# A change to a kernel

A Trainium2 kernel in raw Bass. Each change is traced through the code before it is run; then its result is given, and at the end why.

## The inputs

From the reference program:

~~~python
kernel_name = 'mk_flamingo_gated_d1_seqx_r2_4460f4'
~~~

The reference program's inputs, by name, type and shape:

~~~text
x: float32 [4, 1024, 512]
ctx_1024: float32 [4, 1024, 512]
g_xattn: float32 [1]
g_ffn: float32 [1]
L0_ffn_w_gate: float32 [1536, 512]
L0_ffn_w_up: float32 [1536, 512]
L0_ffn_w_down: float32 [512, 1536]
~~~

## The kernel

This version passes the check below. Parts that the changes do not touch are left out, as marked.

~~~python
from contextlib import ExitStack
import concourse.bass as bass
import numpy as np
from concourse import mybir
ALU = mybir.AluOpType
ACT = mybir.ActivationFunctionType
AX = mybir.AxisListType
F32 = mybir.dt.float32
F32R = mybir.dt.float32r
F16 = mybir.dt.float16
I16 = mybir.dt.int16
U16 = mybir.dt.uint16
RMAX = bass.bass_isa.ReduceOp.max
B, T, H, NH, HD, I = 4, 1024, 512, 16, 32, 1536
N = B * T
NT = N // 128
OT = I // 128
CC = H // 128
NCH = N // 512
MAGIC = 12582912.0
QMAX = 32767.0
SCALE = float(np.float32(1.0) / np.sqrt(np.float32(HD)))
NU = B * NH // 2
NPAIR = NU // 2
LEAD = 4
class Program:
    def __init__(self, nc, ctx):
        self.nc, self.ctx = nc, ctx
        self.q = {e: [] for e in ("pe", "act", "dve", "pool", "sp")}
        self.sems, self.count = {}, {}
        self.seen = {e: {} for e in self.q}
    def sem(self, name):
        if name not in self.sems:
            self.sems[name] = self.ctx.enter_context(self.nc.semaphore(name))
            self.count[name] = 0
        return self.sems[name]
    def wait(self, eng, waits):
        for t in waits:
            if t is None:
                continue
            name, value = t
            if self.seen[eng].get(name, 0) >= value:
                continue
            self.seen[eng][name] = value
            s = self.sems[name]
            self.q[eng].append(lambda e, s=s, value=value: e.wait_ge(s, value))
    def op(self, eng, fn, waits, sig=True):
        self.wait(eng, waits)
        if not sig:
            self.q[eng].append(fn)
            return None
        name = "s_" + eng
        s = self.sem(name)
        self.count[name] += 1
        self.q[eng].append(lambda e: fn(e).then_inc(s, 1))
        return (name, self.count[name])
    def dma(self, key, out, in_, *waits, eng="sp"):
        self.wait(eng, waits)
        s = self.sem("d_" + key)
        self.count["d_" + key] += 16
        self.q[eng].append(lambda e: e.dma_start(out, in_).then_inc(s, 16))
        return ("d_" + key, self.count["d_" + key])
    def barrier(self):
        now = [(n, v) for n, v in self.count.items()]
        for e in self.q:
            self.wait(e, now)
    def mm(self, o, l, r, start, stop, *w, sig=False, skip=False):
        return self.op("pe", lambda e: e.matmul(o, l, r, start=start, stop=stop, skip_group_check=skip), w, sig)
    def tr(self, o, i, ident, *w, sig=False):
        return self.op("pe", lambda e: e.transpose(o, i, ident), w, sig)
    def act(self, o, i, f, *w, scale=1.0, bias=0.0):
        return self.op("act", lambda e: e.activation(o, i, f, bias=bias, scale=scale), w)
    def tt(self, eng, o, a, b, op, *w, sig=True):
        return self.op(eng, lambda e: e.tensor_tensor(o, a, b, op), w, sig)
    def ts(self, eng, o, a, s1, s2, op0, op1, *w, sig=True):
        if op1 is None:
            return self.op(eng, lambda e: e.tensor_scalar(o, a, s1, None, op0), w, sig)
        return self.op(eng, lambda e: e.tensor_scalar(o, a, s1, s2, op0, op1), w, sig)
    def stt(self, o, a, s, b, op0, op1, *w):
        return self.op("dve", lambda e: e.scalar_tensor_tensor(o, a, s, b, op0, op1), w)
    def maxabs(self, o, i, *w):
        return self.op("dve", lambda e: e.tensor_reduce(o, i, AX.X, ALU.max, apply_absolute_value=True), w)
    def rowmax(self, o, i, *w):
        return self.op("dve", lambda e: e.tensor_reduce(o, i, AX.X, ALU.max), w)
    def rowmin(self, o, i, *w):
        return self.op("dve", lambda e: e.tensor_reduce(o, i, AX.X, ALU.min), w)
    def product_max(self, o, a, b, acc, *w):
        return self.op("dve", lambda e: e.tensor_tensor_reduce(out=o, in0=a, in1=b, scale=1.0, scalar=0.0, op0=ALU.mult,
                                                               op1=ALU.max, accum_out=acc), w)
    def recip(self, o, i, *w):
        return self.op("dve", lambda e: e.reciprocal(o, i), w)
    def copy(self, eng, o, i, *w):
        return self.op(eng, lambda e: e.tensor_copy(o, i), w)
    def fill(self, eng, o, v, *w):
        return self.op(eng, lambda e: e.memset(o, v), w)
class Arena:
    def __init__(self, nc):
        self.nc, self.at, self.end = nc, (nc.sbuf_base + 63) // 64 * 64, nc.sbuf_usable_end // 64 * 64
    def __call__(self, name, shape, dt):
        size = int(np.prod(shape[1:])) * {F32: 4, F32R: 4, F16: 2, I16: 2, U16: 2}[dt]
        t = self.nc.alloc_sbuf_tensor_at(name, shape, dt, offset=self.at)
        self.at += (size + 63) // 64 * 64
        assert self.at <= self.end, (name, self.at, self.end)
        return t
def flamingo_block_kernel(nc, x, ctx_in, gx, gf, wg, wu, wd, cos_d, sin_d, id_d, bias_d, out):
    with ExitStack() as ctx:
        P = Program(nc, ctx)
        A = Arena(nc)
# ... lines 109 to 111 left out
        def _(e):
            for f in P.q["sp"]:
                f(e)
        @block.tensor
        def _(e):
            for f in P.q["pe"]:
                f(e)
        @block.vector
        def _(e):
            for f in P.q["dve"]:
                f(e)
        @block.scalar
        def _(e):
            for f in P.q["act"]:
                f(e)
        @block.gpsimd
        def _(e):
            for f in P.q["pool"]:
                f(e)
def build(nc, ctx, P, A, x, ctx_in, gx, gf, wg, wu, wd, cos_d, sin_d, id_d, bias_d, out):
    x2_d = nc.dram_tensor("x2_scratch", (N, H), F32).ap()
    gate_d = nc.dram_tensor("gate_scratch", (OT, 128, N), F32).ap()
    up_d = nc.dram_tensor("up_scratch", (OT, 128, N), F32).ap()
    wt_d = [[nc.dram_tensor(f"wt{m}{j}_scratch", (128, OT, H), F16).ap() for j in range(2)] for m in range(3)]
# ... lines 136 to 138 left out
    out_rows = out.rearrange("b t c -> (b t) c")
    x2r = x2_d.rearrange("(b i p) c -> b p i c", b=B, p=128)
    quad = [ctx.enter_context(nc.psum_tensor(f"quad{i}", [128, 1024], F32)) for i in range(4)]
    slotb = quad[0:2]
    score = [quad[2][:, 0:512], quad[2][:, 512:1024]]
    odb = [quad[3][:, 0:512], quad[3][:, 512:1024]]
    ident = A("ident", [128, 128], F32)
    gg = A("gg", [128, 2], F32)
    tg = A("tg", [128, 2], F32)
    half = A("half", [128, 8], F32)
    mv1 = A("mv1", [128, NT, 2], F32)
# ... lines 150 to 158 left out
    mxg = A("mxg", [128, 48], F32)
    start_of_phase = A.at
    t_id = P.dma("id", ident[:, :], id_d)
    P.dma("g", gg[:, 0:1], gx.rearrange("(a n) -> a n", a=1).to_broadcast([128, 1]))
    t_g = P.dma("g", gg[:, 1:2], gf.rearrange("(a n) -> a n", a=1).to_broadcast([128, 1]))
    t_tg = P.act(tg[:, :], gg[:, :], ACT.Tanh, t_g)
    t_half = P.fill("pool", half[:, :], -0.5)
    NXL, NWL, NWQ, NP = 4, 4, 3, 3
    cos = A("cos", [128, 8, HD], F32)
    sin = A("sin", [128, 8, HD], F32)
    biasf = A("biasf", [32, T], F32)
    biasr = A("biasr", [32, T], F32R)
    ones = A("ones", [128, HD], F32)
    xg = [A(f"xg{i}", [128, 8, 128], F32) for i in range(4)]
    cg = [A(f"cg{i}", [128, 8, 128], F32) for i in range(4)]
    xn = A("xn", [128, 8, 128], F32)
    t1 = [A(f"t1{i}", [128, 8, 128], F32) for i in range(2)]
    t2 = A("t2", [128, 8, 128], F32)
    hi = [A(f"hi{i}", [128, T], F32R) for i in range(2)]
    lo = [A(f"lo{i}", [128, T], F32R) for i in range(2)]
    QA = [A(f"QA{i}", [128, 2 * T], F32R) for i in range(4)]
    KA = [A(f"KA{i}", [128, 2 * T], F32R) for i in range(4)]
    Pb = [A(f"P{i}", [128, 2, 512], F32) for i in range(NP)]
    odT = [A(f"odT{i}", [128, T], F32) for i in range(2)]
    rdn = [A(f"rdn{i}", [128, 8, 2], F32) for i in range(2)]
    x2s = [A(f"x2s{i}", [128, 8, 128], F32) for i in range(2)]
    cm = [A(f"cm{i}", [128, 16], F32) for i in range(2)]
    crow = [A(f"crow{i}", [16, 128], F32R) for i in range(2)]
    st1 = [A(f"st1{i}", [128, 6], F32) for i in range(2)]
    st2 = A("st2", [128, 8, 4, 6], F32)
    rmx = A("rmx", [128, 8, 4], F32)
    rmn = A("rmn", [128, 8, 4], F32)
    ya = [A(f"ya{i}", [128, 8], F32) for i in range(4)]
    xl = [A(f"xl{i}", [128, H], F32) for i in range(NXL)]
    wsc = A("wsc", [128, 12 * 16], F32)
    wrc = A("wrc", [128, 12 * 16], F32)
    wl = [A(f"wl{i}", [128, 512], F32) for i in range(NWL)]
    wq = [A(f"wq{i}", [128, 512], F32) for i in range(NWQ)]
    wh = [[A(f"wh{i}{j}", [128, 512], F16) for j in range(2)] for i in range(2)]
    end_of_attention = A.at
    P.dma("cs", cos[:, :, :], cos_d)
    t_cs = P.dma("cs", sin[:, :, :], sin_d)
    t_bf = P.dma("bias", biasf[:, :], bias_d)
    t_ones = P.fill("pool", ones[:, :], 1.0)
    slot_free = [None, None]
    slot_at = [0]
    def slot():
        k = slot_at[0] % 2
        slot_at[0] += 1
        return k, slotb[k]
# ... lines 209 to 212 left out
        t0 = P.tt("pool", nwt[1][:, :], nwt[0][:, :], half[:, :], ALU.pow, t, t_half)
# ... lines 214 to 219 left out
    xl_free = [None] * NXL
    st_free = [None, None]
    t_rs1 = [None] * B
    t_xl = {}
    def ln1_steps(first, last):
        a, z = 8 * first, 8 * last
        for n in range(a, z + 2):
            if n < z:
                k = n % NXL
                t_xl[n] = P.dma(f"xl{k}", xl[k][:, :], x_rows[128 * n:128 * n + 128, :], xl_free[k])
            if n >= a + 2:
                m = n - 2
                t = P.op("dve", lambda e, m=m: e.bn_stats(st1[m % 2][:, :], xl[m % NXL][:, :]), [t_xl[m], st_free[m % 2]])
                xl_free[m % NXL] = t
                st_free[m % 2] = P.op("dve", lambda e, m=m: e.bn_aggr(mv1[:, m, :], st1[m % 2][:, :]), [t])
                if m % 8 == 7:
                    t_rs1[m // 8] = rstd(mv1, rs1, m // 8, st_free[m % 2])
            yield
    wl_free = [None] * NWL
    wq_free = [None] * NWQ
    wh_free = [[None] * 2, [None] * 2]
    sc_free = [None]
    t_w = [[None] * 4 for _ in range(3)]
    n_w = [0]
    def w_tile(m, k):
        if m < 2:
            return (wg, wu)[m][128 * k:128 * k + 128, :]
        return wd[128 * (k // 3):128 * (k // 3) + 128, 512 * (k % 3):512 * (k % 3) + 512]
    def weight_steps(m):
        loaded, scaled = {}, {}
        def load(k):
            j = n_w[0] % NWL
            n_w[0] += 1
            loaded[k] = (j, P.dma(f"wl{j}", wl[j][:, :], w_tile(m, k), wl_free[j]))
# ... lines 254 to 262 left out
        t_rc = P.recip(wrc[:, :], wsc[:, :], t, sc_free[0])
# ... lines 264 to 269 left out
        yield
        t = P.ts("dve", wmx[:, 4 * m + 2:4 * m + 3], wmx[:, 4 * m + 1:4 * m + 2], 1.0 / 256.0, None, ALU.mult, None, t_mx)
        t = P.recip(wmx[:, 4 * m + 3:4 * m + 4], wmx[:, 4 * m + 2:4 * m + 3], t)
        t_sc = P.ts("dve", wsc[:, :], wsc[:, :], wmx[:, 4 * m + 3:4 * m + 4], None, ALU.mult, None, t)
        for k in range(14):
            if k + 2 < 12:
                load(k + 2)
            if k < 12:
                j, t = loaded[k]
                c = k % NWQ
                blk = wl[j][:, :].rearrange("p (b e) -> p b e", e=32)
                rb = wrc[:, 16 * k:16 * k + 16].unsqueeze(2).to_broadcast([128, 16, 32])
                sb = wsc[:, 16 * k:16 * k + 16].unsqueeze(2).to_broadcast([128, 16, 32])
                t = P.tt("dve", blk, blk, rb, ALU.mult, t, t_rc)
                t = P.ts("dve", wl[j][:, :], wl[j][:, :], MAGIC, MAGIC, ALU.add, ALU.subtract, t)
                t = P.tt("pool", wq[c][:, :].rearrange("p (b e) -> p b e", e=32), blk, sb, ALU.mult, t, t_sc, wq_free[c])
                wl_free[j] = t
                scaled[k] = t
                sc_free[0] = t
            if k >= 2:
                n = k - 2
                c, h = n % NWQ, n % 2
                s, ps = slot()
                for a in range(4):
                    tp = P.tr(ps[:, 128 * a:128 * a + 128], wq[c][:, 128 * a:128 * a + 128], ident[:, :],
                              scaled[n], slot_free[s], t_id, sig=a == 3)
                wq_free[c] = tp
# ... lines 297 to 299 left out
                for i, tw in ((0, th), (1, tl)):
                    if m < 2:
                        dst, src = wt_d[m][i][:, n, :], wh[h][i][:, :]
                    else:
                        ct, pc = n // 3, n % 3
                        dst = wt_d[m][i][:, 4 * pc:4 * pc + 4, 128 * ct:128 * ct + 128]
                        src = wh[h][i][:, :].rearrange("p (a n) -> p a n", a=4)
                    wh_free[h][i] = P.dma(f"wh{h}{i}", dst, src, tw)
                t_w[m] = wh_free[0] + wh_free[1]
            yield
    t_load = [None] * NPAIR
    xg_free = [None] * 4
    cg_free = [None] * 4
    t_rope = [[None, None] for _ in range(NPAIR)]
    xn_free = [None]
    t1_free = [None, None]
    t2_free = [None]
    hi_free = [None, None]
    def load_pair(p):
        b, g, k = p // 4, p % 4, p % 4
        c = slice(128 * g, 128 * g + 128)
        tb = P.dma(f"cg{k}", cg[k][:, :, :], cr[b, :, :, c], cg_free[k])
        ta = P.dma(f"xg{k}", xg[k][:, :, :], xr[b, :, :, c], xg_free[k])
        t_load[p] = (ta, tb)
    def normalize(p):
        b, k = p // 4, p % 4
        for i in range(8):
            n = 8 * b + i
            t = P.ts("dve", xn[:, i, :], xg[k][:, i, :], mv1[:, n, 0:1], rs1[:, n:n + 1], ALU.subtract, ALU.mult,
                     t_load[p][0], t_rs1[b], xn_free[0])
        return t
    def rope(p, w, ts_):
        src = cg[p % 4] if w else xn
        v = src[:, :, :].rearrange("p i (h d) -> p i h d", d=HD)
        o1 = t1[w][:, :, :].rearrange("p i (h d) -> p i h d", d=HD)
        o2 = t2[:, :, :].rearrange("p i (h d) -> p i h d", d=HD)
        cb = cos[:, :, :].unsqueeze(2).to_broadcast([128, 8, 4, HD])
        sb = sin[:, :, :].unsqueeze(2).to_broadcast([128, 8, 4, HD])
        ta = P.tt("pool", o1, v, cb, ALU.mult, ts_, t_cs, t1_free[w])
        P.tt("pool", o2[:, :, :, 0:16], v[:, :, :, 16:32], sb[:, :, :, 0:16], ALU.mult, t2_free[0])
        tb = P.tt("pool", o2[:, :, :, 16:32], v[:, :, :, 0:16], sb[:, :, :, 16:32], ALU.mult)
        t = P.tt("pool", t1[w][:, :, :], t1[w][:, :, :], t2[:, :, :], ALU.add, ta, tb)
        t2_free[0] = t
        if w == 0:
            xn_free[0] = tb
        t_rope[p][w] = t
    t_hl = [[None, None] for _ in range(NPAIR)]
    def transposed(p, w):
        s, ps = slot()
        for i in range(8):
            tp = P.tr(ps[:, 128 * i:128 * i + 128], t1[w][:, i, :], ident[:, :], t_rope[p][w], slot_free[s], t_id, sig=i == 7)
        t1_free[w] = tp
        th = P.act(hi[w][:, :], ps[:, :], ACT.Copy, tp, hi_free[w])
        tl = P.tt("dve", lo[w][:, :], ps[:, :], hi[w][:, :], ALU.subtract, th, hi_free[w])
        slot_free[s] = tl
        t_hl[p][w] = (th, tl)
    buf_free = [None] * 4
    t_stack = [None] * NU
    def stack(p):
        (qh, ql), (kh, kl) = t_hl[p]
        for j in range(2):
            u = 2 * p + j
            k = u % 4
            h0 = 2 * (u % 8)
            for a in range(2):
                r = slice(32 * (2 * j + a), 32 * (2 * j + a) + 32)
                c = slice(a * T, a * T + T)
                for w, dst, rows in ((0, QA[k], ((hi, qh), (hi, qh), (lo, ql))), (1, KA[k], ((hi, kh), (lo, kl), (hi, kh)))):
                    for n, (src, ts_) in enumerate(rows):
                        P.dma(f"st{k}", dst[32 * n:32 * n + 32, c].bitcast(F32), src[w][r, :].bitcast(F32), ts_, buf_free[k])
            for i in range(2):
                t = P.dma(f"st{k}", KA[k][96 + i:97 + i, :].bitcast(F32).rearrange("a (h t) -> a h t", h=2),
                          biasr[16 * i + h0:16 * i + h0 + 2, :].bitcast(F32), t_bias, *t_aux[k])
            t_stack[u] = t
        for w in range(2):
            hi_free[w] = t_stack[2 * p + 1]
    cm_free = [None, None]
    crow_free = [None, None]
    t_max = [None] * NU
    t_c = [None] * NU
    def max_step(u, s):
        qt, a = s // 2, s % 2
        k = u % 4
        sl, ps = slot()
        for c in range(2):
            tp = P.mm(ps[:, 512 * c:512 * c + 512], QA[k][0:98, a * T + 128 * qt:a * T + 128 * qt + 128],
                      KA[k][0:98, a * T + 512 * c:a * T + 512 * c + 512], True, True,
                      slot_free[sl], t_stack[u], *t_aux[k], sig=c == 1)
        t = P.rowmax(cm[u % 2][:, 8 * a + qt:8 * a + qt + 1], ps[:, :], tp, cm_free[u % 2])
        slot_free[sl] = t
        t_max[u] = t
    def row_of_maxima(u):
        k = u % 2
        sl, ps = slot()
        tp = P.mm(ps[0:16, 0:128], cm[k][:, :], ident[:, :], True, True, slot_free[sl], t_max[u], t_id, sig=True)
        cm_free[k] = tp
        t = P.act(crow[k][:, :], ps[0:16, 0:128], ACT.Copy, tp, crow_free[k], scale=-1.0)
        slot_free[sl] = t
        t_c[u] = P.dma(f"crow{k}", QA[u % 4][98:99, :].bitcast(F32).rearrange("a (n q) -> a n q", q=128),
                       crow[k][:, :].bitcast(F32), t, t_max[u])
        crow_free[k] = t_c[u]
    S_free = [None, None]
    P_free = [None] * NP
    OD_free = [None, None]
    od_out = [None, None]
    n_step = [0]
    t_od = {}
    def exp_step(u, s):
        qc, kt = s // 8, s % 8
        k = u % 4
        pb = n_step[0] % NP
        n_step[0] += 1
        te = []
        for a in range(2):
            tp = P.mm(score[a], KA[k][0:99, a * T + 128 * kt:a * T + 128 * kt + 128],
                      QA[k][0:99, a * T + 512 * qc:a * T + 512 * qc + 512], True, True,
                      S_free[a], t_c[u], sig=True)
            t = P.act(Pb[pb][:, a, :], score[a], ACT.Exp, tp, P_free[pb], scale=SCALE)
            S_free[a] = t
            te.append(t)
        if s == 15:
            buf_free[k] = tp
        return (u, qc, kt, pb, te)
    def pv_step(u, qc, kt, pb, te):
        p, j = u // 2, u % 2
        z = (2 * u + qc) % 2
        od = odb[z]
        for a in range(2):
            c = 32 * (2 * j + a)
            P.mm(od[32 * a:32 * a + 32, :], cg[p % 4][:, kt, c:c + 32], Pb[pb][:, a, :], kt == 0, kt == 7,
                 OD_free[z], *te, t_load[p][1], t_ones)
        for a in range(2):
            tp = P.mm(od[64 + 32 * a:96 + 32 * a, :], ones[:, :], Pb[pb][:, a, :], kt == 0, kt == 7, sig=a == 1)
        P_free[pb] = tp
        if kt == 7:
            if qc == 1 and j == 1:
                cg_free[p % 4] = tp
            t = P.act(odT[u % 2][:, 512 * qc:512 * qc + 512], od, ACT.Copy, tp, od_out[u % 2])
            OD_free[z] = t
            t_od[(u, qc)] = t
    x2s_free = [None, None]
    rdn_free = [None, None]
    t_x2 = {}
    t_store = [None] * NPAIR
    def post(u):
        p, j = u // 2, u % 2
        b, g, k = p // 4, p % 4, p % 4
        y = x2s[p % 2][:, :, 64 * j:64 * j + 64]
        sl, ps = slot()
        for i in range(8):
            tp = P.tr(ps[:, 128 * i:128 * i + 128], odT[u % 2][:, 128 * i:128 * i + 128], ident[:, :],
                      slot_free[sl], t_od[(u, 0)], t_od[(u, 1)], sig=i == 7)
        od_out[u % 2] = tp
        v = ps[:, :].rearrange("p (i c) -> p i c", c=128)
        t = P.recip(rdn[j][:, :, :], v[:, :, 64::32], tp, rdn_free[j])
        t = P.ts("dve", rdn[j][:, :, :], rdn[j][:, :, :], tg[:, 0:1], None, ALU.mult, None, t, t_tg)
        t = P.tt("dve", y.rearrange("p i (h d) -> p i h d", d=HD), v[:, :, 0:64].rearrange("p i (h d) -> p i h d", d=HD),
                 rdn[j][:, :, :].unsqueeze(3).to_broadcast([128, 8, 2, HD]), ALU.mult, t, x2s_free[p % 2])
        slot_free[sl] = t
        rdn_free[j] = t
        t_x2[u] = P.tt("pool", y, y, xg[k][:, :, 64 * j:64 * j + 64], ALU.add, t)
        if j == 1:
            xg_free[k] = t_x2[u]
            t_store[p] = P.dma(f"x2s{p % 2}", x2r[b, :, :, 128 * g:128 * g + 128], x2s[p % 2][:, :, :], t_x2[u - 1], t_x2[u])
    st2_free = [None]
    t_st2 = [None]
    def post_stats(p, part):
        g, y = p % 4, x2s[p % 2]
        if part < 2:
            for i in range(4 * part, 4 * part + 4):
                t = P.op("dve", lambda e, i=i: e.bn_stats(st2[:, i, g, :], y[:, i, :]), [t_x2[2 * p + 1], t_x2[2 * p], st2_free[0]])
        elif part == 2:
            t = P.rowmax(rmx[:, :, g], y[:, :, :], t_x2[2 * p + 1], st2_free[0])
        else:
            t = P.rowmin(rmn[:, :, g], y[:, :, :], t_x2[2 * p + 1], st2_free[0])
            x2s_free[p % 2] = t
        t_st2[0] = t
    t_ym = [None]
    ya_free = [None]
    def ln2(b):
        s = slice(8 * b, 8 * b + 8)
        for i in range(8):
            t = P.op("dve", lambda e, i=i: e.bn_aggr(mv2[:, 8 * b + i, :], st2[:, i, :, :].rearrange("p g s -> p (g s)")), [t_st2[0]])
        ta = P.rowmax(ya[0][:, :], rmx[:, :, :], t_st2[0], ya_free[0])
        tb = P.rowmin(ya[1][:, :], rmn[:, :, :], t_st2[0])
        st2_free[0] = tb
        tr = rstd(mv2, rs2, b, t)
        t = P.tt("dve", ya[2][:, :], ya[0][:, :], mv2[:, s, 0], ALU.subtract, ta, t)
        t = P.tt("dve", ya[3][:, :], mv2[:, s, 0], ya[1][:, :], ALU.subtract, tb)
        t = P.tt("dve", ya[0][:, :], ya[2][:, :], ya[3][:, :], ALU.max, t)
        t = P.tt("dve", ymax[:, s], ya[0][:, :], rs2[:, s], ALU.mult, t, tr)
        ya_free[0] = t
        t_ym[0] = t
    def side():
        for m in range(3):
            for _ in weight_steps(m):
                yield
                yield
    load_pair(0)
    rope(0, 1, t_load[0][1])
    for _ in ln1_steps(0, 1):
        pass
    rope(0, 0, normalize(0))
    transposed(0, 1)
    transposed(0, 0)
    t_bias = P.copy("dve", biasr[:, :], biasf[:, :], t_bf)
    t_aux = []
    for i in range(4):
        t_aux.append([P.fill("dve", QA[i][96:128, :].bitcast(F32), 1.0), P.fill("dve", KA[i][96:128, :].bitcast(F32), 1.0)])
    jobs = [ln1_steps(1, B), side()]
    def side_step():
        while jobs:
            try:
                next(jobs[0])
                return
            except StopIteration:
                jobs.pop(0)
    prev = None
    for U in range(-2, NU + 2):
        for s in range(16):
            m = U * 16 + s + 16 + LEAD
            if U % 2 == 0:
                p = (U + 4) // 2
                if p < NPAIR and s == 0:
                    load_pair(p)
                if p < NPAIR and s == 4:
                    while t_rs1[p // 4] is None:
                        side_step()
                    rope(p, 1, t_load[p][1])
                    rope(p, 0, normalize(p))
                if s == 1 and (U + 2) // 2 < NPAIR:
                    stack((U + 2) // 2)
            cur = exp_step(U, s) if 0 <= U < NU else None
            if U % 2 == 1 and s in (5, 10) and (U + 3) // 2 < NPAIR:
                transposed((U + 3) // 2, 1 if s == 5 else 0)
            if m % 16 == 1 and 0 < m // 16 <= NU:
                row_of_maxima(m // 16 - 1)
            if 0 <= m // 16 < NU:
                max_step(m // 16, m % 16)
            if prev is not None:
                pv_step(*prev)
            prev = cur
            if s == 3 and 1 <= U <= NU:
                post(U - 1)
            if U % 2 == 0 and 2 <= U <= NU:
                p = U // 2 - 1
                if s in (5, 6, 7, 8):
                    post_stats(p, s - 5)
                if s == 9 and p % 4 == 3:
                    ln2(p // 4)
            if U >= 0:
                side_step()
    while jobs:
        side_step()
    gq_at = A.end - 2 * OT * N
    gq = nc.alloc_sbuf_tensor_at("gq", [128, OT, N], I16, offset=gq_at)
    Wg = [nc.alloc_sbuf_tensor_at(f"Wg{i}", [128, OT, H], F16, offset=A.end - (2 - i) * 2 * OT * H) for i in range(2)]
    A.at = start_of_phase
    x_hi = A("x_hi", [128, CC, N], F16)
    x_lo = A("x_lo", [128, CC, N], F16)
    NEV, GW = 3, 1024
    ev = [A(f"ev{i}", [128, GW], F32) for i in range(NEV)]
    after_x = A.at
    NXF = 4
# ... lines 564 to 566 left out
    def scalar():
        k = n_qs[0]
        n_qs[0] += 1
        return qs[:, k:k + 1]
    def global_max(src, *w):
        a, b = red[2 * n_red[0]], red[2 * n_red[0] + 1]
        n_red[0] += 1
        t = P.rowmax(a[:, :], src, *w)
        t = P.op("pool", lambda e: e.partition_all_reduce(b[:, :], a[:, :], 128, RMAX), [t])
        return b, t
# ... lines 577 to 591 left out
    b0, t = global_max(ymax[:, :], t_ym[0])
# ... lines 593 to 602 left out
    def load_x(n):
        k = n % NXF
        t_xf[n] = P.dma(f"xf{k}", xf[k][:, :], x2_d[128 * n:128 * n + 128, :], xf_free[k], *end)
    def quant_x(n):
        k = n % NXF
        t = P.ts("dve", xf[k][:, :], xf[k][:, :], mv2[:, n, 0:1], rs2[:, n:n + 1], ALU.subtract, ALU.mult, t_xf[n])
        t_xt[n] = P.ts("dve", xf[k][:, :], xf[k][:, :], rx, MAGIC, ALU.mult, ALU.add, t, t_sx)
# ... lines 610 to 612 left out
        ps = quad[3][:, 512 * z:512 * z + 512]
# ... lines 614 to 616 left out
        src = ps.rearrange("p (a n) -> p a n", a=4)
# ... lines 618 to 663 left out
    A.at = after_x
    NGT, NSG = 3, 2
# ... lines 666 to 677 left out
    t_f2 = P.ts("dve", f2, sg, 1.0 / 65536.0, None, ALU.mult, None, t_sg)
    def view(n):
        return gq[:, n // 4, GW * (n % 4):GW * (n % 4) + GW]
    def load_gate(n):
        k = n % NGT
        t_gt[n] = P.dma(f"gt{k}", gt[k][:, :], gate_d[n // 4, :, GW * (n % 4):GW * (n % 4) + GW],
                        gt_free[k], t_gd[(n // 4, n % 4)], gate_done)
    def sigmoid(n, *w):
        k = n % NSG
        t = P.act(sgm[k][:, :], view(n), ACT.Sigmoid, t_gq[n], sgm_free[k], t_sg, scale=sg)
        t = P.ts("dve", sgq[k][:, :], sgm[k][:, :], 65536.0, 65535.0, ALU.mult, ALU.min, t, sgq_free[k])
        sgm_free[k] = t
        return t
# ... lines 691 to 701 left out
    def gate_b(n, r2, t_r2):
        k = n % NSG
        t = sigmoid(n)
        t = P.stt(view(n), sgq[k][:, :], r2, view(n), ALU.mult, ALU.mult, t, t_r2)
        sgq_free[k] = t
        t_gq[n] = t
    Wu_free = [gate_done, gate_done]
    t_wu = [None, None]
    def load_wu(ot):
        k = ot % 2
        for i in range(2):
            t_wu[k] = P.dma(f"Wu{k}", Wu[k][i][:, 0, :], wt_d[1][i][:, ot, :], Wu_free[k], xf_free[0], xf_free[1], xf_free[2], xf_free[3])
# ... lines 714 to 738 left out
    A.at = start_of_phase
    NUF, NUQ = 4, 2
# ... lines 741 to 748 left out
    NXR = 3
# ... lines 750 to 755 left out
    n_uf = [0]
    def load_up(key, ot, sl, w):
        k = n_uf[0] % NUF
        n_uf[0] += 1
        t_uf[key] = (k, P.dma(f"uf{k}", uf[k][:, 0:w], up_d[ot, :, sl], uf_free[k], *end))
    def load_product(n):
        load_up(n, n // 4, slice(GW * (n % 4), GW * (n % 4) + GW), GW)
# ... lines 763 to 781 left out
    def load_o(ch, ot):
        load_up((ch, ot), ot, slice(512 * ch, 512 * ch + 512), 512)
# ... lines 784 to 806 left out
    def load_xr(n):
        k = n % NXR
        t_xr[n] = P.dma(f"xr2{k}", xr2[k][:, :], x2_d[128 * n:128 * n + 128, :], xr_free[k], *end)
# ... lines 810 to 813 left out
        ps = quad[z // 2][:, 512 * (z % 2):512 * (z % 2) + 512]
        sl = slice(128 * i, 128 * i + 128)
# ... lines 816 to 838 left out
_INS = ['x', 'ctx_1024', 'g_xattn', 'g_ffn', 'L0_ffn_w_gate', 'L0_ffn_w_up', 'L0_ffn_w_down']
def constants():
    inv = (1.0 / np.float32(10000.0) ** (np.arange(0, HD, 2, dtype=np.float32) / np.float32(HD))).astype(np.float32)
    ang = np.outer(np.arange(T, dtype=np.float32), inv).astype(np.float32)
    ang = np.concatenate([ang, ang], axis=-1).astype(np.float64)
    cos, sin = np.cos(ang).astype(np.float32), np.sin(ang).astype(np.float32)
    sin[:, :HD // 2] *= -1
    tab = lambda a: np.ascontiguousarray(a.reshape(8, 128, HD).transpose(1, 0, 2))
    slope = 2.0 ** (-8.0 * np.arange(1, NH + 1) / NH)
    row = slope.astype(np.float32).astype(np.float64)[:, None] * (np.arange(T) - (T - 1))[None, :] / SCALE
    top = (row.astype(np.float32).view(np.uint32) & np.uint32(0xFFFFF000)).view(np.float32)
    rest = (row - top).astype(np.float32)
    return {"cos": tab(cos), "sin": tab(sin), "ident": np.eye(128, dtype=np.float32),
            "alibi": np.concatenate([top, rest], axis=0)}
def kernel(**inputs):
    import numpy as _np
    import concourse.bacc as _bacc
    from concourse import mybir as _mybir
    from concourse.bass_utils import run_bass_kernel_spmd as _run
    nc = _bacc.Bacc("TRN2", target_bir_lowering=False, num_devices=1)
    arrays, args = {}, []
    given = {n: _np.ascontiguousarray(inputs[n]) for n in _INS}
    for name, a in {**given, **constants()}.items():
        arrays[f"in_{name}_dram"] = a
        args.append(nc.dram_tensor(f"in_{name}_dram", a.shape, _mybir.dt.from_np(a.dtype), kind="ExternalInput").ap())
    args.append(nc.dram_tensor("out_0_dram", (B, T, H), _mybir.dt.float32, kind="ExternalOutput").ap())
    flamingo_block_kernel(nc, *args)
    r = _run(nc, [arrays], core_ids=[0])
    return r.results[0]["out_0_dram"]
~~~

## The check

Each version is built for the chip and then run in the instruction-level simulator with its race detector on. The run must end, and the outputs must be finite and agree with the reference within bounds. A version can fail by a data race, a semaphore race, a deadlock, NaN or inf, wrong values, a read of memory that it has not written, or a refusal by the build. The simulator fills memory that was never written with NaN and refuses most reads of bytes that still belong to an earlier tile.

## Change 1, to the kernel above

~~~diff
--- before.py
+++ after.py
@@ -20,9 +20,9 @@
 MAGIC = 12582912.0
 QMAX = 32767.0
 SCALE = float(np.float32(1.0) / np.sqrt(np.float32(HD)))
-NU = B * NH // 2
-NPAIR = NU // 2
-LEAD = 4
+NQ = B * NH // 4
+NHALF = 2 * NQ
+LEAD = 2
 class Program:
     def __init__(self, nc, ctx):
         self.nc, self.ctx = nc, ctx
@@ -141,7 +141,7 @@
     quad = [ctx.enter_context(nc.psum_tensor(f"quad{i}", [128, 1024], F32)) for i in range(4)]
     slotb = quad[0:2]
     score = [quad[2][:, 0:512], quad[2][:, 512:1024]]
-    odb = [quad[3][:, 0:512], quad[3][:, 512:1024]]
+    num, den = quad[3][:, 0:512], quad[3][:, 512:1024]
     ident = A("ident", [128, 128], F32)
     gg = A("gg", [128, 2], F32)
     tg = A("tg", [128, 2], F32)
@@ -163,14 +163,13 @@
     t_g = P.dma("g", gg[:, 1:2], gf.rearrange("(a n) -> a n", a=1).to_broadcast([128, 1]))
     t_tg = P.act(tg[:, :], gg[:, :], ACT.Tanh, t_g)
     t_half = P.fill("pool", half[:, :], -0.5)
-    NXL, NWL, NWQ, NP = 4, 4, 3, 3
+    NXL, NWL, NWQ, NP = 4, 3, 2, 4
     cos = A("cos", [128, 8, HD], F32)
     sin = A("sin", [128, 8, HD], F32)
-    biasf = A("biasf", [32, T], F32)
     biasr = A("biasr", [32, T], F32R)
     ones = A("ones", [128, HD], F32)
-    xg = [A(f"xg{i}", [128, 8, 128], F32) for i in range(4)]
-    cg = [A(f"cg{i}", [128, 8, 128], F32) for i in range(4)]
+    xg = [A(f"xg{i}", [128, 8, 128], F32) for i in range(3)]
+    cg = [A(f"cg{i}", [128, 8, 128], F32) for i in range(3)]
     xn = A("xn", [128, 8, 128], F32)
     t1 = [A(f"t1{i}", [128, 8, 128], F32) for i in range(2)]
     t2 = A("t2", [128, 8, 128], F32)
@@ -178,9 +177,11 @@
     lo = [A(f"lo{i}", [128, T], F32R) for i in range(2)]
     QA = [A(f"QA{i}", [128, 2 * T], F32R) for i in range(4)]
     KA = [A(f"KA{i}", [128, 2 * T], F32R) for i in range(4)]
-    Pb = [A(f"P{i}", [128, 2, 512], F32) for i in range(NP)]
-    odT = [A(f"odT{i}", [128, T], F32) for i in range(2)]
-    rdn = [A(f"rdn{i}", [128, 8, 2], F32) for i in range(2)]
+    Pb = [A(f"P{i}", [128, 4, 512], F32) for i in range(NP)]
+    Ps = [A(f"Ps{i}", [128, 4, 512], F32) for i in range(2)]
+    numT = A("numT", [128, 512], F32)
+    denT = A("denT", [128, 512], F32)
+    rdn = [A(f"rdn{i}", [128, 4, 4], F32) for i in range(2)]
     x2s = [A(f"x2s{i}", [128, 8, 128], F32) for i in range(2)]
     cm = [A(f"cm{i}", [128, 16], F32) for i in range(2)]
     crow = [A(f"crow{i}", [16, 128], F32R) for i in range(2)]
@@ -189,16 +190,17 @@
     rmx = A("rmx", [128, 8, 4], F32)
     rmn = A("rmn", [128, 8, 4], F32)
     ya = [A(f"ya{i}", [128, 8], F32) for i in range(4)]
-    xl = [A(f"xl{i}", [128, H], F32) for i in range(NXL)]
     wsc = A("wsc", [128, 12 * 16], F32)
     wrc = A("wrc", [128, 12 * 16], F32)
+    x_and_w = A.at
+    xl = [A(f"xl{i}", [128, H], F32) for i in range(NXL)]
+    A.at = x_and_w
     wl = [A(f"wl{i}", [128, 512], F32) for i in range(NWL)]
     wq = [A(f"wq{i}", [128, 512], F32) for i in range(NWQ)]
     wh = [[A(f"wh{i}{j}", [128, 512], F16) for j in range(2)] for i in range(2)]
     end_of_attention = A.at
     P.dma("cs", cos[:, :, :], cos_d)
     t_cs = P.dma("cs", sin[:, :, :], sin_d)
-    t_bf = P.dma("bias", biasf[:, :], bias_d)
     t_ones = P.fill("pool", ones[:, :], 1.0)
     slot_free = [None, None]
     slot_at = [0]
@@ -274,18 +276,6 @@
         for k in range(14):
             if k + 2 < 12:
                 load(k + 2)
-            if k < 12:
-                j, t = loaded[k]
-                c = k % NWQ
-                blk = wl[j][:, :].rearrange("p (b e) -> p b e", e=32)
-                rb = wrc[:, 16 * k:16 * k + 16].unsqueeze(2).to_broadcast([128, 16, 32])
-                sb = wsc[:, 16 * k:16 * k + 16].unsqueeze(2).to_broadcast([128, 16, 32])
-                t = P.tt("dve", blk, blk, rb, ALU.mult, t, t_rc)
-                t = P.ts("dve", wl[j][:, :], wl[j][:, :], MAGIC, MAGIC, ALU.add, ALU.subtract, t)
-                t = P.tt("pool", wq[c][:, :].rearrange("p (b e) -> p b e", e=32), blk, sb, ALU.mult, t, t_sc, wq_free[c])
-                wl_free[j] = t
-                scaled[k] = t
-                sc_free[0] = t
             if k >= 2:
                 n = k - 2
                 c, h = n % NWQ, n % 2
@@ -306,44 +296,59 @@
                         src = wh[h][i][:, :].rearrange("p (a n) -> p a n", a=4)
                     wh_free[h][i] = P.dma(f"wh{h}{i}", dst, src, tw)
                 t_w[m] = wh_free[0] + wh_free[1]
+            if k < 12:
+                j, t = loaded[k]
+                c = k % NWQ
+                blk = wl[j][:, :].rearrange("p (b e) -> p b e", e=32)
+                rb = wrc[:, 16 * k:16 * k + 16].unsqueeze(2).to_broadcast([128, 16, 32])
+                sb = wsc[:, 16 * k:16 * k + 16].unsqueeze(2).to_broadcast([128, 16, 32])
+                t = P.tt("dve", blk, blk, rb, ALU.mult, t, t_rc)
+                t = P.ts("dve", wl[j][:, :], wl[j][:, :], MAGIC, MAGIC, ALU.add, ALU.subtract, t)
+                t = P.tt("pool", wq[c][:, :].rearrange("p (b e) -> p b e", e=32), blk, sb, ALU.mult, t, t_sc, wq_free[c])
+                wl_free[j] = t
+                scaled[k] = t
+                sc_free[0] = t
             yield
-    t_load = [None] * NPAIR
-    xg_free = [None] * 4
-    cg_free = [None] * 4
-    t_rope = [[None, None] for _ in range(NPAIR)]
+    t_load = [None] * NQ
+    xg_free = [None] * 3
+    cg_free = [None] * 3
+    t_rope = [[None, None] for _ in range(NQ)]
     xn_free = [None]
     t1_free = [None, None]
     t2_free = [None]
     hi_free = [None, None]
-    def load_pair(p):
-        b, g, k = p // 4, p % 4, p % 4
+    def load_quad(p):
+        b, g, k = p // 4, p % 4, p % 3
         c = slice(128 * g, 128 * g + 128)
         tb = P.dma(f"cg{k}", cg[k][:, :, :], cr[b, :, :, c], cg_free[k])
         ta = P.dma(f"xg{k}", xg[k][:, :, :], xr[b, :, :, c], xg_free[k])
         t_load[p] = (ta, tb)
     def normalize(p):
-        b, k = p // 4, p % 4
+        b, k = p // 4, p % 3
         for i in range(8):
             n = 8 * b + i
             t = P.ts("dve", xn[:, i, :], xg[k][:, i, :], mv1[:, n, 0:1], rs1[:, n:n + 1], ALU.subtract, ALU.mult,
                      t_load[p][0], t_rs1[b], xn_free[0])
         return t
     def rope(p, w, ts_):
-        src = cg[p % 4] if w else xn
+        src = cg[p % 3] if w else xn
         v = src[:, :, :].rearrange("p i (h d) -> p i h d", d=HD)
         o1 = t1[w][:, :, :].rearrange("p i (h d) -> p i h d", d=HD)
         o2 = t2[:, :, :].rearrange("p i (h d) -> p i h d", d=HD)
         cb = cos[:, :, :].unsqueeze(2).to_broadcast([128, 8, 4, HD])
         sb = sin[:, :, :].unsqueeze(2).to_broadcast([128, 8, 4, HD])
         ta = P.tt("pool", o1, v, cb, ALU.mult, ts_, t_cs, t1_free[w])
+        yield
         P.tt("pool", o2[:, :, :, 0:16], v[:, :, :, 16:32], sb[:, :, :, 0:16], ALU.mult, t2_free[0])
         tb = P.tt("pool", o2[:, :, :, 16:32], v[:, :, :, 0:16], sb[:, :, :, 16:32], ALU.mult)
+        yield
         t = P.tt("pool", t1[w][:, :, :], t1[w][:, :, :], t2[:, :, :], ALU.add, ta, tb)
         t2_free[0] = t
         if w == 0:
             xn_free[0] = tb
         t_rope[p][w] = t
-    t_hl = [[None, None] for _ in range(NPAIR)]
+        yield
+    t_hl = [[None, None] for _ in range(NQ)]
     def transposed(p, w):
         s, ps = slot()
         for i in range(8):
@@ -354,13 +359,12 @@
         slot_free[s] = tl
         t_hl[p][w] = (th, tl)
     buf_free = [None] * 4
-    t_stack = [None] * NU
+    t_stack = [[None, None] for _ in range(NQ)]
     def stack(p):
         (qh, ql), (kh, kl) = t_hl[p]
         for j in range(2):
-            u = 2 * p + j
-            k = u % 4
-            h0 = 2 * (u % 8)
+            k = 2 * (p % 2) + j
+            h0 = 4 * (p % 4) + 2 * j
             for a in range(2):
                 r = slice(32 * (2 * j + a), 32 * (2 * j + a) + 32)
                 c = slice(a * T, a * T + T)
@@ -370,104 +374,115 @@
             for i in range(2):
                 t = P.dma(f"st{k}", KA[k][96 + i:97 + i, :].bitcast(F32).rearrange("a (h t) -> a h t", h=2),
                           biasr[16 * i + h0:16 * i + h0 + 2, :].bitcast(F32), t_bias, *t_aux[k])
-            t_stack[u] = t
+            t_stack[p][j] = t
         for w in range(2):
-            hi_free[w] = t_stack[2 * p + 1]
+            hi_free[w] = t_stack[p][1]
     cm_free = [None, None]
     crow_free = [None, None]
-    t_max = [None] * NU
-    t_c = [None] * NU
-    def max_step(u, s):
-        qt, a = s // 2, s % 2
-        k = u % 4
+    t_max = [None] * NHALF
+    t_c = [None] * NHALF
+    def max_step(H, n):
+        p, qc, h, qt = H // 2, H % 2, n % 4, n // 4
+        j, a = h // 2, h % 2
+        k = 2 * (p % 2) + j
+        q0 = a * T + 512 * qc + 128 * qt
         sl, ps = slot()
         for c in range(2):
-            tp = P.mm(ps[:, 512 * c:512 * c + 512], QA[k][0:98, a * T + 128 * qt:a * T + 128 * qt + 128],
+            tp = P.mm(ps[:, 512 * c:512 * c + 512], QA[k][0:98, q0:q0 + 128],
                       KA[k][0:98, a * T + 512 * c:a * T + 512 * c + 512], True, True,
-                      slot_free[sl], t_stack[u], *t_aux[k], sig=c == 1)
-        t = P.rowmax(cm[u % 2][:, 8 * a + qt:8 * a + qt + 1], ps[:, :], tp, cm_free[u % 2])
+                      slot_free[sl], t_stack[p][j], *t_aux[k], sig=c == 1)
+        t = P.rowmax(cm[H % 2][:, 4 * h + qt:4 * h + qt + 1], ps[:, :], tp, cm_free[H % 2])
         slot_free[sl] = t
-        t_max[u] = t
-    def row_of_maxima(u):
-        k = u % 2
+        t_max[H] = t
+    def row_of_maxima(H):
+        p, qc, k = H // 2, H % 2, H % 2
         sl, ps = slot()
-        tp = P.mm(ps[0:16, 0:128], cm[k][:, :], ident[:, :], True, True, slot_free[sl], t_max[u], t_id, sig=True)
+        tp = P.mm(ps[0:16, 0:128], cm[k][:, :], ident[:, :], True, True, slot_free[sl], t_max[H], t_id, sig=True)
         cm_free[k] = tp
         t = P.act(crow[k][:, :], ps[0:16, 0:128], ACT.Copy, tp, crow_free[k], scale=-1.0)
         slot_free[sl] = t
-        t_c[u] = P.dma(f"crow{k}", QA[u % 4][98:99, :].bitcast(F32).rearrange("a (n q) -> a n q", q=128),
-                       crow[k][:, :].bitcast(F32), t, t_max[u])
-        crow_free[k] = t_c[u]
+        for j in range(2):
+            u = 2 * (p % 2) + j
+            for a in range(2):
+                q0 = a * T + 512 * qc
+                t_c[H] = P.dma(f"crow{k}", QA[u][98:99, q0:q0 + 512].bitcast(F32).rearrange("a (n q) -> a n q", q=128),
+                               crow[k][8 * j + 4 * a:8 * j + 4 * a + 4, :].bitcast(F32), t, t_max[H])
+        crow_free[k] = t_c[H]
     S_free = [None, None]
-    P_free = [None] * NP
-    OD_free = [None, None]
-    od_out = [None, None]
+    P_free = [()] * NP
     n_step = [0]
-    t_od = {}
-    def exp_step(u, s):
-        qc, kt = s // 8, s % 8
-        k = u % 4
-        pb = n_step[0] % NP
-        n_step[0] += 1
-        te = []
-        for a in range(2):
-            tp = P.mm(score[a], KA[k][0:99, a * T + 128 * kt:a * T + 128 * kt + 128],
-                      QA[k][0:99, a * T + 512 * qc:a * T + 512 * qc + 512], True, True,
-                      S_free[a], t_c[u], sig=True)
-            t = P.act(Pb[pb][:, a, :], score[a], ACT.Exp, tp, P_free[pb], scale=SCALE)
-            S_free[a] = t
-            te.append(t)
-        if s == 15:
+    t_sum = {}
+    Ps_free = [None, None]
+    def scores(H, kt, h, pb):
+        p, qc, j, a = H // 2, H % 2, h // 2, h % 2
+        k = 2 * (p % 2) + j
+        tp = P.mm(score[a], KA[k][0:99, a * T + 128 * kt:a * T + 128 * kt + 128],
+                  QA[k][0:99, a * T + 512 * qc:a * T + 512 * qc + 512], True, True, S_free[a], t_c[H], sig=True)
+        t = P.act(Pb[pb][:, h, :], score[a], ACT.Exp, tp, *P_free[pb], scale=SCALE)
+        S_free[a] = t
+        if qc == 1 and kt == 7:
             buf_free[k] = tp
-        return (u, qc, kt, pb, te)
-    def pv_step(u, qc, kt, pb, te):
-        p, j = u // 2, u % 2
-        z = (2 * u + qc) % 2
-        od = odb[z]
-        for a in range(2):
-            c = 32 * (2 * j + a)
-            P.mm(od[32 * a:32 * a + 32, :], cg[p % 4][:, kt, c:c + 32], Pb[pb][:, a, :], kt == 0, kt == 7,
-                 OD_free[z], *te, t_load[p][1], t_ones)
-        for a in range(2):
-            tp = P.mm(od[64 + 32 * a:96 + 32 * a, :], ones[:, :], Pb[pb][:, a, :], kt == 0, kt == 7, sig=a == 1)
-        P_free[pb] = tp
+        return t
+    def pair_sum(H, n, b0, b1, t0, t1_):
+        t_sum[(H, n)] = P.tt("pool", Ps[n % 2][:, :, :], Pb[b0][:, :, :], Pb[b1][:, :, :], ALU.add, t0, t1_, Ps_free[n % 2])
+        for k in (b0, b1):
+            P_free[k] = P_free[k] + (t_sum[(H, n)],)
+    num_free, den_free = [None], [None]
+    numT_free, denT_free = [None], [None]
+    t_numT, t_denT = {}, {}
+    def pv_step(H, kt, pb, te):
+        p, qc = H // 2, H % 2
+        for h in range(4):
+            tp = P.mm(num[32 * h:32 * h + 32, :], cg[p % 3][:, kt, 32 * h:32 * h + 32], Pb[pb][:, h, :], kt == 0, kt == 7,
+                      num_free[0], te, t_load[p][1], sig=h == 3)
+        P_free[pb] = P_free[pb] + (tp,)
+        if kt % 2 == 1 and kt > 1:
+            n = (kt - 3) // 2
+            for h in range(4):
+                td = P.mm(den[32 * h:32 * h + 32, :], ones[:, :], Ps[n % 2][:, h, :], n == 0, False,
+                          den_free[0], t_sum[(H, n)], t_ones, sig=h == 3)
+            Ps_free[n % 2] = td
+        if kt >= 6:
+            for h in range(4):
+                tp = P.mm(den[32 * h:32 * h + 32, :], ones[:, :], Pb[pb][:, h, :], False, kt == 7, sig=h == 3)
+            P_free[pb] = (tp,)
         if kt == 7:
-            if qc == 1 and j == 1:
-                cg_free[p % 4] = tp
-            t = P.act(odT[u % 2][:, 512 * qc:512 * qc + 512], od, ACT.Copy, tp, od_out[u % 2])
-            OD_free[z] = t
-            t_od[(u, qc)] = t
+            if qc == 1:
+                cg_free[p % 3] = tp
+            num_free[0] = t_numT[H] = P.act(numT[:, :], num, ACT.Copy, tp, numT_free[0])
+            den_free[0] = t_denT[H] = P.act(denT[:, :], den, ACT.Copy, tp, denT_free[0])
     x2s_free = [None, None]
     rdn_free = [None, None]
     t_x2 = {}
-    t_store = [None] * NPAIR
-    def post(u):
-        p, j = u // 2, u % 2
-        b, g, k = p // 4, p % 4, p % 4
-        y = x2s[p % 2][:, :, 64 * j:64 * j + 64]
+    t_store = [None] * NQ
+    def post(H):
+        p, qc = H // 2, H % 2
+        b, g, k = p // 4, p % 4, p % 3
+        y = x2s[p % 2][:, 4 * qc:4 * qc + 4, :]
         sl, ps = slot()
         for i in range(8):
-            tp = P.tr(ps[:, 128 * i:128 * i + 128], odT[u % 2][:, 128 * i:128 * i + 128], ident[:, :],
-                      slot_free[sl], t_od[(u, 0)], t_od[(u, 1)], sig=i == 7)
-        od_out[u % 2] = tp
-        v = ps[:, :].rearrange("p (i c) -> p i c", c=128)
-        t = P.recip(rdn[j][:, :, :], v[:, :, 64::32], tp, rdn_free[j])
-        t = P.ts("dve", rdn[j][:, :, :], rdn[j][:, :, :], tg[:, 0:1], None, ALU.mult, None, t, t_tg)
-        t = P.tt("dve", y.rearrange("p i (h d) -> p i h d", d=HD), v[:, :, 0:64].rearrange("p i (h d) -> p i h d", d=HD),
-                 rdn[j][:, :, :].unsqueeze(3).to_broadcast([128, 8, 2, HD]), ALU.mult, t, x2s_free[p % 2])
+            src = (numT if i < 4 else denT)[:, 128 * (i % 4):128 * (i % 4) + 128]
+            tp = P.tr(ps[:, 128 * i:128 * i + 128], src, ident[:, :], slot_free[sl], t_numT[H], t_denT[H], sig=i == 7)
+        numT_free[0] = denT_free[0] = tp
+        v = ps[:, 0:512].rearrange("p (i h d) -> p i h d", i=4, d=HD)
+        d = ps[:, 512:1024].rearrange("p (i c) -> p i c", c=128)
+        t = P.recip(rdn[qc][:, :, :], d[:, :, 0::32], tp, rdn_free[qc])
+        t = P.ts("dve", rdn[qc][:, :, :], rdn[qc][:, :, :], tg[:, 0:1], None, ALU.mult, None, t, t_tg)
+        t = P.tt("dve", y.rearrange("p i (h d) -> p i h d", d=HD), v,
+                 rdn[qc][:, :, :].unsqueeze(3).to_broadcast([128, 4, 4, HD]), ALU.mult, t, x2s_free[p % 2])
         slot_free[sl] = t
-        rdn_free[j] = t
-        t_x2[u] = P.tt("pool", y, y, xg[k][:, :, 64 * j:64 * j + 64], ALU.add, t)
-        if j == 1:
-            xg_free[k] = t_x2[u]
-            t_store[p] = P.dma(f"x2s{p % 2}", x2r[b, :, :, 128 * g:128 * g + 128], x2s[p % 2][:, :, :], t_x2[u - 1], t_x2[u])
+        rdn_free[qc] = t
+        t_x2[H] = P.tt("pool", y, y, xg[k][:, 4 * qc:4 * qc + 4, :], ALU.add, t)
+        if qc == 1:
+            xg_free[k] = t_x2[H]
+            t_store[p] = P.dma(f"x2s{p % 2}", x2r[b, :, :, 128 * g:128 * g + 128], x2s[p % 2][:, :, :], t_x2[H - 1], t_x2[H])
     st2_free = [None]
     t_st2 = [None]
     def post_stats(p, part):
         g, y = p % 4, x2s[p % 2]
         if part < 2:
             for i in range(4 * part, 4 * part + 4):
-                t = P.op("dve", lambda e, i=i: e.bn_stats(st2[:, i, g, :], y[:, i, :]), [t_x2[2 * p + 1], t_x2[2 * p], st2_free[0]])
+                t = P.op("dve", lambda e, i=i: e.bn_stats(st2[:, i, g, :], y[:, i, :]), [t_x2[2 * p], t_x2[2 * p + 1], st2_free[0]])
         elif part == 2:
             t = P.rowmax(rmx[:, :, g], y[:, :, :], t_x2[2 * p + 1], st2_free[0])
         else:
@@ -491,21 +506,36 @@
         ya_free[0] = t
         t_ym[0] = t
     def side():
+        for i in range(NWL):
+            wl_free[i] = xl_free[i]
+        wq_free[0] = xl_free[NWL]
         for m in range(3):
             for _ in weight_steps(m):
                 yield
                 yield
-    load_pair(0)
-    rope(0, 1, t_load[0][1])
+    def prepare(p):
+        yield from rope(p, 1, t_load[p][1])
+        yield from rope(p, 0, normalize(p))
+    load_quad(0)
+    for _ in rope(0, 1, t_load[0][1]):
+        pass
     for _ in ln1_steps(0, 1):
         pass
-    rope(0, 0, normalize(0))
-    transposed(0, 1)
-    transposed(0, 0)
-    t_bias = P.copy("dve", biasr[:, :], biasf[:, :], t_bf)
+    for _ in rope(0, 0, normalize(0)):
+        pass
+    load_quad(1)
+    load_quad(2)
+    t = P.dma("bias", Pb[NP - 1][0:32, 0:2, :].rearrange("p a n -> p (a n)"), bias_d)
+    t_bias = P.copy("dve", biasr[:, :], Pb[NP - 1][0:32, 0:2, :].rearrange("p a n -> p (a n)"), t)
+    P_free[NP - 1] = (t_bias,)
     t_aux = []
     for i in range(4):
         t_aux.append([P.fill("dve", QA[i][96:128, :].bitcast(F32), 1.0), P.fill("dve", KA[i][96:128, :].bitcast(F32), 1.0)])
+    transposed(0, 1)
+    transposed(0, 0)
+    stack(0)
+    for _ in prepare(1):
+        pass
     jobs = [ln1_steps(1, B), side()]
     def side_step():
         while jobs:
@@ -515,40 +545,60 @@
             except StopIteration:
                 jobs.pop(0)
     prev = None
-    for U in range(-2, NU + 2):
-        for s in range(16):
-            m = U * 16 + s + 16 + LEAD
-            if U % 2 == 0:
-                p = (U + 4) // 2
-                if p < NPAIR and s == 0:
-                    load_pair(p)
-                if p < NPAIR and s == 4:
-                    while t_rs1[p // 4] is None:
-                        side_step()
-                    rope(p, 1, t_load[p][1])
-                    rope(p, 0, normalize(p))
-                if s == 1 and (U + 2) // 2 < NPAIR:
-                    stack((U + 2) // 2)
-            cur = exp_step(U, s) if 0 <= U < NU else None
-            if U % 2 == 1 and s in (5, 10) and (U + 3) // 2 < NPAIR:
-                transposed((U + 3) // 2, 1 if s == 5 else 0)
-            if m % 16 == 1 and 0 < m // 16 <= NU:
-                row_of_maxima(m // 16 - 1)
-            if 0 <= m // 16 < NU:
-                max_step(m // 16, m % 16)
-            if prev is not None:
-                pv_step(*prev)
-            prev = cur
-            if s == 3 and 1 <= U <= NU:
-                post(U - 1)
-            if U % 2 == 0 and 2 <= U <= NU:
-                p = U // 2 - 1
-                if s in (5, 6, 7, 8):
-                    post_stats(p, s - 5)
-                if s == 9 and p % 4 == 3:
-                    ln2(p // 4)
-            if U >= 0:
+    pending = []
+    for g in range(-8 - LEAD, 8 * NHALF + 10):
+        hf, s = g // 8, g % 8
+        m = g + 8 + LEAD
+        p, qc = hf // 2, hf % 2
+        inside = 0 <= hf < NHALF
+        if hf >= 0 and qc == 0 and s == 4 and 3 <= p + 2 < NQ:
+            load_quad(p + 2)
+        if hf >= 0 and qc == 0 and s == 6 and p + 2 < NQ:
+            while t_rs1[(p + 2) // 4] is None:
                 side_step()
+            pending.append(prepare(p + 2))
+        if pending and next(pending[0], True):
+            pending.pop(0)
+        if (g == -4 or (hf >= 0 and qc == 0 and s == 1 and p > 0)) and max(p, 0) + 1 < NQ:
+            if g == -4:
+                transposed(1, 1)
+                transposed(1, 0)
+            stack(max(p, 0) + 1)
+        if hf >= 0 and qc == 1 and s in (5, 7) and p + 2 < NQ:
+            transposed(p + 2, 1 if s == 5 else 0)
+        if inside:
+            pb = n_step[0] % NP
+            n_step[0] += 1
+            te = [scores(hf, s, 0, pb), scores(hf, s, 1, pb)]
+        hm, im = m // 8, m % 8
+        if 0 <= hm < NHALF:
+            max_step(hm, 2 * im)
+        if inside:
+            te.append(scores(hf, s, 2, pb))
+        if im == 0 and 1 <= hm <= NHALF:
+            row_of_maxima(hm - 1)
+        if 0 <= hm < NHALF:
+            max_step(hm, 2 * im + 1)
+        if inside:
+            te.append(scores(hf, s, 3, pb))
+        if prev is not None:
+            pv_step(*prev)
+        if inside:
+            P_free[pb] = ()
+            if s in (1, 3, 5):
+                pair_sum(hf, s // 2, prev[2], pb, prev[3], te[3])
+            prev = (hf, s, pb, te[3])
+        else:
+            prev = None
+        if s == 2 and 1 <= hf <= NHALF:
+            post(hf - 1)
+        if qc == 0 and 1 <= p <= NQ:
+            if s in (4, 5, 6, 7):
+                post_stats(p - 1, s - 4)
+        if qc == 1 and s == 0 and 1 <= p <= NQ and p % 4 == 0:
+            ln2(p // 4 - 1)
+        if hf >= 0:
+            side_step()
     while jobs:
         side_step()
     gq_at = A.end - 2 * OT * N
@@ -846,8 +896,9 @@
     tab = lambda a: np.ascontiguousarray(a.reshape(8, 128, HD).transpose(1, 0, 2))
     slope = 2.0 ** (-8.0 * np.arange(1, NH + 1) / NH)
     row = slope.astype(np.float32).astype(np.float64)[:, None] * (np.arange(T) - (T - 1))[None, :] / SCALE
-    top = (row.astype(np.float32).view(np.uint32) & np.uint32(0xFFFFF000)).view(np.float32)
-    rest = (row - top).astype(np.float32)
+    part = lambda a: (a.astype(np.float32).view(np.uint32) & np.uint32(0xFFFFF000)).view(np.float32)
+    top = part(row)
+    rest = part(row - top)
     return {"cos": tab(cos), "sin": tab(sin), "ident": np.eye(128, dtype=np.float32),
             "alibi": np.concatenate([top, rest], axis=0)}
 def kernel(**inputs):
~~~

### Trace

**Step 1, the hunks.**
- Constants: `NQ=16`, `NHALF=32`, `LEAD=2`.
- PSUM: `num` is bank 6 and `den` bank 7.
- SBUF: `biasf` is gone; `xg` and `cg` have 3 buffers; `Pb` is 4×8192 B; `Ps`, `numT` and `denT` are new; `xl` shares bytes with `wl`/`wq`; NWL=3, NWQ=2.
- `weight_steps`: the scaling block moves below the transposes.
- `load_quad`, `normalize`: index `p % 3`. `rope` becomes a generator.
- `stack`, `max_step`, `row_of_maxima`: re-indexed by quad and half; four crow DMAs per half.
- `scores`, `pair_sum`, `pv_step`, `post`: a new denominator path.
- `side`, preamble and main loop are rewritten; the alibi `rest` is truncated.

**Step 2, space.** The attention buffers from `cos`, in bytes:
- cos+sin 2048, biasr 4096, ones 128, xg+cg 24576, xn 4096, t1 8192, t2 4096: 47232.
- hi+lo 16384, QA+KA 65536: 129152.
- Pb 32768, Ps 16384, numT+denT 4096, rdn 128, x2s 8192: 190720.
- cm 128, crow 1024, st1 128, st2 768, rmx+rmn 256, ya 256, wsc+wrc 1536: 194816.
- wl 6144, wq 4096, wh 4096: 209152.

The Trainium skill's SBUF page puts usable space near 208 KiB, 212992 B, which leaves 3840 B for the prelude. The printed prelude tensors take 1152 B (ident 512, gg, tg and half 192, mv1 256, mxg 192). Lines 150 to 158 are left out; 2688 B remain for them and `sbuf_base`. Among them `mv2`, `rs1`, `rs2`, `ymax` and `wmx` are small. No overflow can be shown.

**Step 3, xl against wl and wq.** `wl[0..2]` cover `xl[0..2]`; `wq[0]` starts at offset 6144, which is `xl[3]`. Does a weight load overtake layer-norm reads? `jobs` runs `ln1_steps` to StopIteration before `side()` starts. `side` then sets `wl_free[i] = xl_free[i]` and `wq_free[0] = xl_free[NWL]`, tokens of the last `bn_stats` reads. `wq[1]` starts at 8192, past `xl`. The alias is ordered.

**Step 4, weight loop.** At k=2, `load(4)` takes slot 1, whose `wl_free[1]` came from k=1. The transposes of n=0 set `wq_free[0]`; then the block for k=2 writes `wq[0]` waiting on it. With the block still above, two buffers would have lacked that token. At k=13 only n=11 is transposed. The first pass over the weights is left out, so its prefetch depth with three buffers is not judged.

**Step 5, quad loads.** `load_quad(3)` runs at p=1, half 2, s=4, and writes slot 0. `cg_free[0]` is set by `pv_step` of half 1, kt=7, issued at half 2 s=0. `xg_free[0]` is set by `post(1)` at half 2 s=2. Pool's rope reads of `cg[0]` precede through t_rope and the PE chain. `load_quad(15)` at p=13 has the same spacing. Quads 1 and 2 load up front.

**Step 6, the generators.** `prepare(2)` is appended at g=6. Six `next` calls (g=6 to 11) finish both ropes; the seventh at g=12 returns True and pops. `transposed(2,1)` is at g=13 and `transposed(2,0)` at g=15, so `t_rope` exists. `normalize` is evaluated at the fourth call and waits on `xn_free`. `t1_free` came from g=-4. For p+2=4, the side steps have already set `t_rs1[1]`, and the `while t_rs1[...]` loop is only a guard.

**Step 7, stack and hi_free.** `hi_free[w] = t_stack[p][1]` names only the j=1 semaphore. Can the j=0 DMAs still read `hi`? `max_step(2,0)` at g=6 makes PE wait on `t_stack[1][0]`; the PE transposes of `transposed(2,...)` come later, and the ACT write waits on their token. For quad 0, `max_step(0,0)` is at g=-10 and `transposed(1,...)` at g=-4. For buffer reuse, `stack(2)` at g=17 waits on `buf_free`, set by half 1's kt=7 at g=15.

**Step 8, maxima.** n runs 0 to 15; column `4*h+qt` fills all 16 columns of `cm`. The DMA for j, a takes rows 8j+4a to +4, and its destination `q0 = a*T + 512*qc` receives 4×128 = 512 elements. `row_of_maxima(H)` runs at g=8H-2, two steps before its scores; H=31 runs at g=246. The four DMAs add 64 to `d_crow`; `t_c` is the full total, and the next write of that crow waits on it, so no partial count can satisfy a wait. Row 98 is outside `max_step`'s `0:98`, and `scores` of the other half use other columns.

**Step 9, Pb lifetime.** Step 0 of a half writes pb 0. At s=1, `pv_step` adds its token and `pair_sum(H,0)` adds the Pool token to buffers 0 and 1. At s=2, `pv_step` for kt=1 appends to the already present t_sum. Buffer 0 is rewritten at s=4 with both tokens in `*P_free[pb]`. `P_free[pb] = ()` follows all four exps of the step and precedes `pair_sum`, so it drops nothing still needed. For kt 6 and 7 the last den matmul replaces the num token, and it is later on PE. `Pb[3]` as bias staging is guarded by `(t_bias,)`.

**Step 10, Ps and den.** Sums are made at s=1,3,5 and consumed by `pv_step` kt=3,5,7 at s=4, s=6 and the next s=0. n=2 rewrites Ps[0] at s=5 after `Ps_free[0]` from s=4; the next half writes it at s=1 after s=0. den receives pairs 01, 23, then 6 directly, pair 45, then 7: every kt once. Start occurs once per quadrant at n=0, stop at kt=7. As the Trainium skill's PSUM page describes, `first_mm` clears only the written quadrants of the bank, so the four head groups do not erase each other; num and den sit in different banks. Direct den matmuls carry no waits, but the num matmuls just before waited on `te`.

**Step 11, evacuation.** The ACT copies wait on the last PE token; the next num write waits `num_free`, the next den write `den_free`. `post(H)` at s=2 waits both tokens and sets `numT_free` before the next copy at s=0. Denominators appear at columns 0::32 as [128,4,4], matching `rdn`; v is [128,4,4,32]. The DVE multiply has one PSUM and one SBUF tensor, which is legal. Output goes to tiles 4qc to 4qc+3.

**Step 12, x2s and the tail.** `x2s_free` is the rowmin token at s=7; quad p+2 writes only at half 2p+5. No printed line waits on `t_store` before that rewrite. Later SP DMAs whose completions PE awaits lie between: `stack(p+3)` for most quads, and crow DMAs for p=13. The skill's DMA page says a later completion on the same queue of an engine implies earlier reads finished there, and a four-row crow transfer may use only four engines, so this link is thinner at the tail. More than two halves (over 16 steps) of compute separate them. It remains a possible ordering gap. The loop ends at g=265: `post(31)` at 258, `post_stats` at 260 to 263, `ln2(3)` at 264.

**Step 13, remaining.** Parameter `H` shadows the constant only where the constant is not read. Truncating `rest` still leaves about 24 bits with `top`. Tokens exist only after emission, so every wait points backwards in emission order and no cycle forms. Later phases take over the bytes in left-out lines.

**Step 14, weighing.** No certain fault appears. The riskiest new access is the Pool read of `Pb` in `pair_sum` against the exp four steps later, closed by `P_free[k] = P_free[k] + (t_sum[(H, n)],)`. The residual doubts are the tight SBUF total, the unseen first weight pass and the `x2s` store at the tail. The forecast is a pass.

Verdict before the run: it passes the check (chance of passing: 77 in 100).

### Result

The version failed with a data race.

~~~text
RaceCondition: Single-core race (core 0)
WRITE(x2s1_115) without proper synchronization with prior op READ(x2s1_115) that updates d_x2s1 to 112, but this WRITE only waited on d_x2s1 >= 96. The prior op is SDMA packets on HWDGE queue of SP (qSPDynamicHW) engines 0,1,2,3,4,5,6,7,8,9,10,11,12,13,14,15 (#791 on engine 0).
Prior Instruction I-1264 :  SP DMACopy wait:S[s_pool]>=289 out=[dt.float32@x2_scratch_set+1572992:[[512, 128], [65536, 8], [1, 128]]] in=[dt.float32@x2s1_115_set:[[1024, 128], [128, 8], [1, 128]]] queue=qSPDynamicHW mode=Copy oob_is_err=True cce_op=AluOpType.bypass single_packet=False ant_dge_precooked=True  update:S[d_x2s1]+=16
Current Instruction I-14447 : DVE TensorTensor wait:S[s_dve]>=1226 out=[dt.float32@x2s1_115_set:[[1024, 128], [1, 512]]] in=[dt.float32@quad0_set:[[1024, 128], [1, 512]], dt.float32@rdn0_112_set:[[16, 128], [1, 16], [0, 32]]] op=AluOpType.mult  update:S[s_dve]++1
~~~

## Trying a fix

Step 12 found this. `d_x2s1` reaches 112 at the seventh odd store, quad 13. I-14447, reading `rdn0`, is `post(30)` of quad 15 overwriting `x2s[1]`, with only 96 assured. The multiply needs `t_store[p - 2]`.

~~~diff
--- before.py
+++ after.py
@@ -470,5 +470,6 @@
         t = P.ts("dve", rdn[qc][:, :, :], rdn[qc][:, :, :], tg[:, 0:1], None, ALU.mult, None, t, t_tg)
         t = P.tt("dve", y.rearrange("p i (h d) -> p i h d", d=HD), v,
-                 rdn[qc][:, :, :].unsqueeze(3).to_broadcast([128, 4, 4, HD]), ALU.mult, t, x2s_free[p % 2])
+                 rdn[qc][:, :, :].unsqueeze(3).to_broadcast([128, 4, 4, HD]), ALU.mult, t, x2s_free[p % 2],
+                 t_store[p - 2] if p >= 2 else None)
         slot_free[sl] = t
         rdn_free[qc] = t
~~~

DVE now waits for the store's full count before the first overwrite; the second half follows on DVE, and Pool's in-place add follows the multiply. The store was emitted two quads earlier and depends only on older Pool adds, so no cycle appears. No space or total changes. The race came near the end of attention, so the later phases and the numerical result remain unproved, but their code is nearly untouched. Chance of passing: 87 in 100.

The patched version passed the check.

The pass bears out the cause: with this one hunk alone the race is gone and no later fault appears in the check, though the patched version was not run on a chip. It is a cure, since the overwriting multiply now waits for the full count of the slot's previous store. It gives up only the freedom to run that multiply while the store still reads, and no part of the change.

## Why change 1 failed

The deciding rule, from the Trainium skill's DMA page and the message, is that the read is proved finished by its own full count, or by later completions on the same queue that together cover every engine it used. Before the change, the 16-row `crow` DMAs likely gave that cover at the tail; after it, four-row ones prove nothing about the other twelve engines. The missing order is real on a chip; three halves of work separate the pair, so whether the data is corrupted depends on timing, and this was not run on one.

The trace in hindsight. Step 12 reached the exact place, then let "More than two halves (over 16 steps) of compute" soften it. Elapsed work is not ordering. Step 14 turned this into "No certain fault appears" and named the Pool read of `Pb` as the riskiest access, although `P_free` closes that one and nothing closed the store.

The printed attention code pointed to it: the last `stack` is that of quad 15, issued at half 28, s=1, just before the store at s=2, leaving only four-engine crow DMAs among the attention transfers that are awaited; quad 14's own store uses more engines, but no printed line waits for it before `post(30)`. The weight transfers also run on SP, and their step count rests partly on left-out lines; that they gave no cover here is shown by the message, not by the printed code.

The old kernel also freed `x2s` by the rowmin token alone. Its protection at the tail was likely `QA[u % 4][98:99, :]` with `"a (n q) -> a n q"` from `crow[k][:, :]`: 16 rows, hence 16 engines, issued for u=29, 30 and 31 after the store and awaited by `exp_step` before `post(30)`. The trace never compared the two shapes. Step 2's space doubt and step 4's unseen weight pass did not stop the patched version, which keeps both.

To carry over. When a change splits a DMA into pieces with fewer rows, recount its engines and check which buffer reuses had leaned on its completion instead of on their own store's semaphore. Check the last loop trips, where other covering DMAs have stopped.
